# A change to a kernel

A Trainium2 kernel in raw Bass. Each change is traced through the code before it is run; then its result is given, and at the end why.

## The inputs

The reference program's inputs, by name, type and shape:

~~~text
L0_attn_hidden_states: float32 [16, 256, 128]
L0_attn_Wq: float32 [128, 128]
L0_attn_bq: float32 [128]
L0_attn_Wk: float32 [128, 128]
L0_attn_bk: float32 [128]
L0_attn_Wv: float32 [128, 128]
L0_attn_bv: float32 [128]
L0_attn_W1: float32 [128, 128]
L0_attn_b1: float32 [128]
L0_attn_W2: float32 [128, 16]
L0_attn_b2: float32 [16]
L0_ffn_router_w: float32 [32, 128]
L0_ffn_router_bias: float32 [32]
L0_ffn_gate_w: float32 [32, 128, 128]
L0_ffn_up_w: float32 [32, 128, 128]
L0_ffn_down_w: float32 [32, 128, 128]
L0_ffn_sgate_w: float32 [512, 128]
L0_ffn_sup_w: float32 [512, 128]
L0_ffn_sdown_w: float32 [128, 512]
L1_attn_ln1_g: float32 [128]
L1_attn_ln1_b: float32 [128]
L1_attn_ln2_g: float32 [128]
L1_attn_ln2_b: float32 [128]
L1_attn_time_decay: float32 [128]
L1_attn_time_first: float32 [128]
L1_attn_time_mix_k: float32 [128]
L1_attn_time_mix_v: float32 [128]
L1_attn_time_mix_r: float32 [128]
L1_attn_att_Wk: float32 [128, 128]
L1_attn_att_Wv: float32 [128, 128]
L1_attn_att_Wr: float32 [128, 128]
L1_attn_att_Wo: float32 [128, 128]
L1_attn_cm_k: float32 [128]
L1_attn_cm_r: float32 [128]
L1_attn_ffn_Wk: float32 [512, 128]
L1_attn_ffn_Wr: float32 [128, 128]
L1_attn_ffn_Wv: float32 [128, 512]
L1_ffn_shared_w1: float32 [512, 128]
L1_ffn_shared_w2: float32 [128, 512]
L1_ffn_experts_w1: float32 [8, 512, 128]
L1_ffn_experts_w2: float32 [8, 128, 512]
L1_ffn_gate_w: float32 [8, 128]
~~~

## The kernel

This version passes the check below. Parts that the changes do not touch are left out, as marked.

~~~python
import itertools
from contextlib import ExitStack
import numpy as np
import concourse.bass as bass
from concourse import mybir
F32 = mybir.dt.float32
F32R = mybir.dt.float32r
BF16 = mybir.dt.bfloat16
I32 = mybir.dt.int32
ALU = mybir.AluOpType
ACT = mybir.ActivationFunctionType
AX = mybir.AxisListType
P = 128
NB, T = 16, 256
TILES = NB * T // P
GROUPS = 8
TPG = TILES // GROUPS
GW = TPG * P
# ... lines 19 to 38 left out
FROM = 1
# ... lines 40 to 75 left out
def build(nc, a, out):
    top = ExitStack()
    with top:
# ... lines 79 to 119 left out
        sorted_rows = [[nc.dram_tensor(f"e{layer}_xs{i}", (n, P), F32, kind="Internal").ap() for i in range(2)]
                       for layer, n in enumerate((ROWS0, ROWS1))]
        rows_cleared = [nc.alloc_semaphore(f"e{layer}_rows_cleared") for layer in range(2)]
# ... lines 123 to 196 left out
        with ExitStack() as s:
            x_loaded = [semaphore("x_loaded") for _ in range(XPARTS)]
            made = semaphore("constants_made")
            with nc.Block() as block:
                @block.sync
                def _(sp):
                    per = NB // XPARTS
                    for i in range(XPARTS):
                        sp.dma_start(x_tok[:, i * per * T:(i + 1) * per * T].rearrange("p (b u c) -> p b u c", u=TPB, c=P),
# ... lines 206 to 226 left out
def attention0(nc, a, env):
# ... lines 228 to 230 left out
    with phase:
# ... lines 232 to 243 left out
        with ExitStack() as s:
# ... lines 245 to 247 left out
            ps = [s.enter_context(nc.psum_tensor(f"ps{i}", [P, GW], F32)) for i in range(8)]
# ... lines 249 to 276 left out
            down = {"q": ps[5], "k": ps[6]}
            with nc.Block() as block:
                @block.sync
                def _(sp):
                    for n in w:
                        sp.dma_start(w[n][:, :], a[n]).then_inc(weights, 16)
                    for n in b:
                        sp.dma_start(b[n][:, :], a[n]).then_inc(weights, 16)
                    for i, n in enumerate("qk"):
                        sp.dma_start(w_qk[:, i * P:(i + 1) * P], a["W" + n]).then_inc(weights, 16)
                        sp.dma_start(b_qk[:, i * P:(i + 1) * P],
                                     a["b" + n].rearrange("c o -> o c").partition_broadcast(P)).then_inc(weights, 16)
                    sp.wait_ge(cleared, FROM + 4)
                    for r in range(2):
                        sp.dma_start(w2[:, r * HR:r * HR + HEADS], a["W2"]).then_inc(weights, 16)
                        sp.dma_start(b2[r * HR:r * HR + HEADS, :], a["b2"]).then_inc(weights, 16)
                    for rows, done in zip(env["sorted_rows"], env["rows_cleared"]):
                        for x in rows:
                            sp.dma_start(x.rearrange("(p n) c -> p n c", p=P),
# ... lines 296 to 305 left out
                def _(pe):
# ... lines 307 to 335 left out
                    def step(g, u):
# ... lines 337 to 344 left out
                        if not is_at(g, 0):
                            for x in "qk":
                                pe.wait_ge(up_sb[x], FROM + g)
                                pe.wait_ge(pr_sb[x], FROM + g - 1)
                                nc.tensor.matmul(down[x][0:PR, :], w2[:, :], gelu[x][:, :],
# ... lines 350 to 359 left out
                def _(act):
                    for rows, first in ((slice(0, HR), 0), (slice(HR, PR), HR), (slice(PR, P), 0)):
                        nc.scalar.activation(pick[rows, :].rearrange("p (h t) -> p h t", t=P),
                                             ident[rows, first:first + HEADS].unsqueeze(2).broadcast_to(
# ... lines 364 to 395 left out
                def _(dve):
# ... lines 397 to 470 left out
                    def projections(g):
                        for x in "qk":
                            dve.wait_ge(pr_ps[x], FROM + g + 1)
                            nc.vector.tensor_scalar(at(proj[x], g * GW, GW), down[x][0:PR, :], b2[:, :], None,
# ... lines 475 to 762 left out
                                for j in range(TPB):
                                    vo = (j * HEADS + head) * HV
                                    last = nc.tensor.matmul(
                                        pso[ic * 2 + head // HALF][:, o:o + HV],
                                        mask[parity][quad][j][:, h * T + ic * P:h * T + ic * P + P],
                                        vals[parity][:, vo:vo + HV], start=(j == 0 and not signs),
                                        stop=(j == TPB - 1), skip_group_check=True)
                        last.then_inc(masked, 1)
                    def step(b_, parity):
                        now, before = not is_at(b_, NB), not is_at(b_, 0)
                        if now:
                            spread_q(b_, 0)
                        if before:
                            mask_values(b_ - 1, 1 - parity, 0)
                            mask_values(b_ - 1, 1 - parity, 1)
                        if now:
                            spread_q(b_, 2)
                        if before:
                            mask_values(b_ - 1, 1 - parity, 2)
                            mask_values(b_ - 1, 1 - parity, 3)
                        if now:
                            spread_q(b_, 1)
                            spread_q(b_, 3)
                    pipelined(pe, NB, step)
WE0, WE1 = 3 * P, 2 * CH1 * P
BIG = float(2 ** 30)
def routed(nc, a, env, layer):
    x_tok, y_tok, h_tok, ident = (env[n] for n in ("x_tok", "y_tok", "h_tok", "ident"))
    stats, mean, rstd, spread = (env[n] for n in ("stats", "mean", "rstd", "spread"))
    gated = layer == 0
    E, K, SH, WE = ((E0, K0, SH0, WE0), (E1, K1, CH1, WE1))[layer]
    pre = f"e{layer}_"
    LW = E + 8
    NP, PT, GPP = 2, TILES // 2, GROUPS // 2
    PE_COLS = PT * E
    JT = -(-(K * PT + E - 1) // TPG) * TPG
    JQ = JT // TPG
    QUADS = NP * JQ
    ROWS = JT * P
    SU = GROUPS * SH
    XB, YB, GB, LAG = 4, 4, 4 if gated else 8, 9 if gated else 6
    TURN_X, TURN_H, DOWN = 2, 2, 3 if gated else 4
    BEHIND = 2
    TURN_AT = (9, 12, 15, 18)
    AT_TOTALS, AT_RANKS, AT_OWNERS = (17, 19, 22) if gated else (23, 26, 29)
    xs, cleared = env["sorted_rows"][layer], env["rows_cleared"][layer]
    assert ROWS == (ROWS0, ROWS1)[layer]
    ys = [nc.dram_tensor(f"{pre}ys{i}", (ROWS, P), F32, kind="Internal").ap() for i in range(1 if gated else NP)]
    if gated:
# ... lines 812 to 817 stand in the diff
        def bank(name, n=1):
            return s.enter_context(nc.psum_tensor(pre + "ps_" + name, [P, n * GW], F32))
        sem = lambda n: env["semaphore"](pre + n)
        plain = lambda n: env["plain_semaphore"](pre + n)
        SPLIT = (("sgate0", SH * P), ("sup0", SH * P)) if gated else (("sw1", SH * P),)
        w_hi = {n: tb(n + "_hi", c, F32R) for n, c in SPLIT}
        w_lo = {n: tb(n + "_lo", c, F32R) for n, c in SPLIT}
        w_down = tb("w_down", SH * P)
        w_all = tb("w_all", E * WE)
        router, bias = tb("router", E), tb("bias", E) if gated else None
        if gated:
            scale_y, shift_y, shift_x = tb("scale_y", TILES), tb("shift_y", TILES), tb("shift_x", TILES)
        else:
            scale_y, shift_y, shift_x = env["scale_y1"], env["shift_y1"], env["shift_x1"]
        ADDED, SCALED, NORMED = (0, 0, 0) if gated else (GPP, 2, 2)
        logits, left = tb("logits", PT * LW), tb("left", PT * LW)
        best, chosen, total = tb("best", PT * 8), tb("chosen", PT * 8), tb("total", PT)
        mask = tb("mask", PE_COLS, BF16)
        later, ones_bf = tb("later", P, BF16), tb("ones_bf", P, BF16)
        flow, one_row = tb("flow", PE_COLS), tb("one_row", E)
        count, padded, ends, base = (tb(n, E) for n in ("count", "padded", "ends", "base"))
        upto = tb("upto", PE_COLS)
        tile_start, below, owner = tb("tile_start", 1), tb("below", E), tb("owner", 1)
        gates, places = tb("gates", TILES * E), tb("places", TILES * E)
        place8 = tb("place8", TILES * 8)
        rows_of = env["rows_of0"] if gated else tb("rows_of", TILES * K, I32)
        tile_cols = tb("tile_cols", NP * JT, I32, rows=1)
        pick, weight = tb("pick", PE_COLS), env["weight0"] if gated else tb("weight", K * TILES)
        HB, TB = 4, 2 if gated else 3
        hidden, h_turned = ([tb(f"{n}{i}", GW) for i in range(k)] for n, k in (("hidden", HB), ("h_turned", TB)))
        x_rows = [tb(f"x_rows{i}", GW) for i in range(XB)]
        w_stage = x_rows[:len(SPLIT)]
        OWN = 4 if gated else GROUPS
        h_hi, h_lo = ([tb(f"{n}{i}", GW, F32R) for i in range(OWN)] for n in ("h_hi", "h_lo"))
        h_fm = [tb(f"h_fm{i}", GW) for i in range(OWN)]
        with ExitStack() as lent:
            def early(name, dt=F32):
                return [lent.enter_context(nc.sbuf_tensor(f"{pre}{name}{g}", [P, GW], dt)) for g in range(OWN, GROUPS)]
            h_hi, h_lo, h_fm = h_hi + early("h_hi", F32R), h_lo + early("h_lo", F32R), h_fm + early("h_fm")
        y_rows = [tb(f"y_rows{i}", GW) for i in range(YB)]
        got = [tb(f"got{i}", K * P) for i in range(GB)]
        x_turned = [tb(f"x_turned{i}", GW) for i in range(2)]
        L = logits[:, :].rearrange("p (t e) -> p t e", e=LW)
        R = left[:, :].rearrange("p (t e) -> p t e", e=LW)
        B = best[:, :].rearrange("p (t e) -> p t e", e=8)
        C = chosen[:, :].rearrange("p (t e) -> p t e", e=8)
        M = mask[:, :].rearrange("p (t e) -> p t e", e=E)
        G = gates[:, :].rearrange("p (t e) -> p t e", e=E)
# ... lines 866 to 871 left out
        else:
            ps_up, ps_hh, ps_yy = ([bank(f"{n}{i}") for i in range(2)] for n in ("up", "h", "y"))
            ps_x, ps_l = [bank("x")], bank("l")
            ps_t, ps_count, ps_sum = ps_x[0], ps_hh[0], ps_yy
        small, big, staged = map(sem, ("small", "big", "staged"))
        hi_made, lo_made, constants = map(sem, ("hi_made", "lo_made", "constants"))
        y_scaled, y_normed, x_added, x_scaled = map(sem, ("y_scaled", "y_normed", "x_added", "x_scaled"))
        stats_own, root_own, hi_sb, table_read = map(sem, ("stats_own", "root_own", "hi_sb", "table_read"))
        h_ready, fm_ps, fm_sb, lo_sb, logit_ps, logit_sb = map(
            sem, ("h_ready", "fm_ps", "fm_sb", "lo_sb", "logit_ps", "logit_sb"))
        shifted, exped, mask_ready, counted, summed, ranked, placed, owner_ready, owner_ps = map(
            sem, ("shifted", "exped", "mask_ready", "counted", "summed", "ranked", "placed", "owner_ready", "owner_ps"))
        dve_own, gate_ps, up_ps, silu_ready, hidden_ready, sum_ps, sum_out = map(
            sem, ("dve_own", "gate_ps", "up_ps", "silu_ready", "hidden_ready", "sum_ps", "sum_out"))
        scattered = [plain(f"scattered{i}") for i in range(GROUPS)]
        loaded = [sem(f"loaded{i}") for i in range(XB)]
        stored = [sem(f"stored{i}") for i in range(YB)]
        gathered = [plain(f"gathered{i}") for i in range(GB)]
        x_ps, x_sb, first_ps, t_silu, t_hidden, h_ps, h_sb, y_ps, y_sb = map(
            sem, ("x_ps", "x_sb", "first_ps", "t_silu", "t_hidden", "h_ps", "h_sb", "y_ps", "y_sb"))
        combined, own = sem("combined"), sem("own")
        c_loaded = sem("c_loaded") if gated else None
        normed, x_ready = sem("normed"), sem("x_ready")
        x_stats_done = sem("x_stats_done") if gated else sem("out_stored")
        def bank_h(n):
            return ring[3 * (n + TURN_H) % 4] if gated else ps_hh[n % 2]
        def bank_x(n):
            return ring[(3 * (n - TURN_X) + 1) % 4] if gated else ps_x[0]
        def bank_y(n):
            return ring[(3 * (n + DOWN) + 2) % 4] if gated else ps_yy[n % 2]
        def tile(x, t):
            return x[:, t * P:(t + 1) * P]
        def group(x, g):
            return x[:, g * GW:(g + 1) * GW]
        with nc.Block() as block:
            @block.sync
            def _(sp):
                sp.dma_start(router[:, :], a["router" if gated else "gate_w1"]).then_inc(small, 16)
                if gated:
                    sp.dma_start(bias[:, :], a["router_bias"].partition_broadcast(P)).then_inc(small, 16)
                for i, (n, c) in enumerate(SPLIT):
                    sp.dma_start(w_stage[i][:, :], a[n]).then_inc(staged, 16)
                sp.dma_start(w_down[:, :], a["sdown0" if gated else "sw2"]).then_inc(big, 16)
                WC = E // 4 * WE
                for i in range(4):
                    sp.dma_start(w_all[:, i * WC:(i + 1) * WC],
                                 a["w0" if gated else "w1"][:, i * WC:(i + 1) * WC]).then_inc(big, 16)
                if gated:
# ... lines 920 to 941 stand in the diff
                        sp.dma_start(env["out"][g * BPG:(g + 1) * BPG].rearrange("b (u p) c -> p b u c", p=P),
                                     group(x_tok, g).rearrange("p (b u c) -> p b u c", u=TPB, c=P)).then_inc(
                                         x_stats_done, 16)
                    sp.wait_ge(x_stats_done, FROM + 16 * GROUPS)
                else:
                    for i in range(YB):
                        sp.wait_ge(stored[i], FROM + 16 * ((QUADS - 1 - i) // YB + 1))
                    sp.wait_ge(c_loaded, FROM + 16 * len(RWKV_IN))
            @block.gpsimd
            def _(pool):
                nc.gpsimd.memset(ones_bf[:, :], 1.0).then_inc(constants, 1)
                nc.gpsimd.memset(later[:, :], -1.0).then_inc(constants, 1)
                nc.gpsimd.memset(one_row[:, :], 1.0).then_inc(constants, 1)
                flow3 = flow[:, :].rearrange("p (e t) -> p e t", t=PT)
                nc.gpsimd.memset(flow3[:, :, 0:1], 0.0).then_inc(constants, 1)
                nc.gpsimd.memset(flow3[:, :, 1:PT], 1.0).then_inc(constants, 1)
                nc.gpsimd.iota(tile_start[:, 0:1], pattern=[[P * P, 1]], base=0, channel_multiplier=P,
                               allow_small_or_imprecise_dtypes=True).then_inc(constants, 1)
                pool.wait_ge(constants, FROM + 6)
                nc.gpsimd.affine_select(out=later[:, :], in_=later[:, :], compare_op=ALU.is_ge, fill=0.0, base=0,
                                        pattern=[[-1, P]], channel_multiplier=1).then_inc(constants, 1)
                for i, (n, c) in enumerate(SPLIT):
                    pool.wait_ge(staged, FROM + 16 * len(SPLIT))
                    nc.gpsimd.tensor_copy(w_hi[n][:, :], w_stage[i][:, :]).then_inc(hi_made, 1)
                    pool.wait_ge(hi_made, FROM + i + 1)
                    nc.gpsimd.tensor_tensor(w_lo[n][:, :], w_stage[i][:, :], w_hi[n][:, :].bitcast(F32),
                                            ALU.subtract).then_inc(lo_made, 1)
                if gated:
                    env["renew_semaphores"](pool)
                pool.wait_ge(cleared, 16 * NP)
                for part in range(NP):
                    pool.wait_ge(placed, FROM + part + 1)
                    for t in range(part * PT, (part + 1) * PT):
                        for k in range(K):
                            nc.gpsimd.indirect_dma_start(
                                out=xs[part], out_offset=bass.IndirectOffsetOnAxis(ap=rows_of[:, t * K + k:t * K + k + 1], axis=0),
                                in_=tile(h_tok, t), in_offset=None, bounds_check=ROWS - 1).then_inc(scattered[t // TPG], 16)
                        if (t + 1) * K % 8 == 0:
                            pool.wait_ge(scattered[t // TPG], 16 * K * (t % TPG + 1))
                for part in range(OVER):
                    last = (part + 1) * JQ
                    for i in range(YB):
                        pool.wait_ge(stored[i], FROM + 16 * ((last - 1 - i) // YB + 1))
                    for t in range(part * PT, (part + 1) * PT):
                        if t >= GB:
                            pool.wait_ge(combined, FROM + t - GB + 1)
                        for k in range(K):
                            nc.gpsimd.indirect_dma_start(
                                out=got[t % GB][:, k * P:(k + 1) * P], out_offset=None, in_=ys[part],
                                in_offset=bass.IndirectOffsetOnAxis(ap=rows_of[:, t * K + k:t * K + k + 1], axis=0),
                                bounds_check=ROWS - 1).then_inc(gathered[t % GB], 16)
            @block.tensor
            def _(pe):
# ... lines 995 to 1030 left out
                def shared_first(n):
                    g, i = divmod(n, SH)
# ... lines 1033 to 1042 left out
                def shared_second(n):
                    g, i = divmod(n, SH)
# ... lines 1045 to 1048 left out
                    pe.wait_ge(hidden_ready, FROM + n + 1)
                    for t in range(TPG):
                        last = nc.tensor.matmul(ps_sum[g % len(ps_sum)][:, t * P:(t + 1) * P],
                                                hidden[n % HB][:, t * P:(t + 1) * P], w_down[:, i * P:(i + 1) * P],
                                                start=(i == 0 and t == 0), stop=(i == SH - 1), skip_group_check=True)
                    last.then_inc(sum_ps, 1)
                def unit(n):
                    shared_first(n)
                    if n >= BEHIND:
                        shared_second(n - BEHIND)
                for g in range(GPP + 1):
                    if g < GPP:
                        turn(g)
                    if g:
                        route(g - 1)
                if gated:
                    turn(GPP)
                    turn(GPP + 1)
                    totals(0)
                    ranks(0)
                    owners(0)
                    for g in range(GPP, GROUPS):
                        if g >= GPP + 2:
                            turn(g)
                        route(g)
                else:
                    totals(0)
                    unit(0)
                    ranks(0)
                    unit(1)
                    owners(0)
                for n in range(0 if gated else 2, SU):
                    unit(n)
                    if not gated and n in TURN_AT:
                        turn(GPP + TURN_AT.index(n))
                    if not gated and n - 2 in TURN_AT:
                        route(GPP + TURN_AT.index(n - 2))
                    if n == AT_TOTALS:
                        totals(1)
                    if n == AT_RANKS:
                        ranks(1)
                    if n == AT_OWNERS:
                        owners(1)
                for n in range(SU - BEHIND, SU):
                    shared_second(n)
                pe.wait_ge(sum_out, FROM + GROUPS)
                cols = [[pe.alloc_register(f"{pre}col{i}_{t}") for t in range(TPG)] for i in range(4)]
                top = (E - 1) * WE
# ... lines 1097 to 1103 stand in the diff
                        o = slice(t * P, (t + 1) * P)
                        last = nc.tensor.transpose(bank_x(q)[:, o], x_rows[q % XB][:, o], ident[:, :])
                    last.then_inc(x_ps, 1)
                def gate_up(n):
                    pe.reg_load(cols[n % 4], tile_cols[0:1, n * TPG:(n + 1) * TPG])
                    pe.wait_ge(x_sb, FROM + n + 1)
                    pe.wait_ge(t_hidden, FROM + max(n - 1, 0))
                    for t in range(TPG):
                        col = pe.snap(cols[n % 4][t], min_val=0, max_val=top)
                        last = nc.tensor.matmul(ps_gu[n % 2][:, t * 2 * P:(t + 1) * 2 * P],
                                                x_turned[n % 2][:, t * P:(t + 1) * P], at(w_all, col, 2 * P),
                                                start=True, stop=True)
                    last.then_inc(first_ps, 1)
                def turn_h(n):
                    pe.wait_ge(t_hidden, FROM + n + 1)
                    pe.wait_ge(y_sb, FROM + max(n + TURN_H - 1 - DOWN, 0))
                    for t in range(TPG):
                        o = slice(t * P, (t + 1) * P)
                        last = nc.tensor.transpose(bank_h(n)[:, o], hidden[n % HB][:, o], ident[:, :])
# ... lines 1123 to 1129 stand in the diff
                        last = nc.tensor.matmul(bank_y(n)[:, o], h_turned[n % TB][:, o], at(w_all, col + 2 * P, P),
                                                start=True, stop=True)
                    last.then_inc(y_ps, 1)
                def up_wide(n):
                    q, t = divmod(n, TPG)
                    if t == 0:
                        pe.reg_load(cols[q % 2], tile_cols[0:1, n:n + TPG])
                        pe.wait_ge(x_sb, FROM + q + 1)
                    pe.wait_ge(t_hidden, FROM + max(n - 1, 0))
                    col = pe.snap(cols[q % 2][t], min_val=0, max_val=top)
                    nc.tensor.matmul(ps_up[n % 2][:, :], x_turned[q % 2][:, t * P:(t + 1) * P], at(w_all, col, CH1 * P),
                                     start=True, stop=True).then_inc(first_ps, 1)
                def turn_wide(n):
                    pe.wait_ge(t_hidden, FROM + n + 1)
                    pe.wait_ge(h_sb, FROM + max(n - 1, 0))
                    for i in range(CH1):
                        o = slice(i * P, (i + 1) * P)
                        last = nc.tensor.transpose(bank_h(n)[:, o], hidden[n % HB][:, o], ident[:, :])
                    last.then_inc(h_ps, 1)
                def down_wide(n):
                    q, t = divmod(n, TPG)
                    pe.wait_ge(h_sb, FROM + n + 1)
                    if t == 0:
                        pe.wait_ge(y_sb, FROM + max(q - 1, 0))
                    for i in range(CH1):
                        col = pe.snap(cols[q % 2][t], min_val=0, max_val=top)
                        last = nc.tensor.matmul(bank_y(q)[:, t * P:(t + 1) * P], h_turned[n % TB][:, i * P:(i + 1) * P],
# ... lines 1157 to 1175 stand in the diff
                        if 0 <= n - TURN_H < QUADS * TPG:
                            turn_wide(n - TURN_H)
                        if n % TPG == 1 and n // TPG + 1 < QUADS:
                            turn_x(n // TPG + 1)
                        if n >= DOWN:
# ... lines 1181 to 1188 stand in the diff
            @block.scalar
            def _(act):
                def norm_y(g):
                    act.wait_ge(y_scaled, FROM + 1)
                    for t in range(g * TPG, (g + 1) * TPG):
                        last = nc.scalar.activation(tile(y_tok, t), tile(y_tok, t), ACT.Identity,
                                                    bias=shift_y[:, t:t + 1], scale=scale_y[:, t:t + 1])
                    last.then_inc(y_normed, 1)
                def norm_x(g):
                    if g // 2 >= SCALED:
                        act.wait_ge(x_scaled, FROM + g // 2 + 1 - SCALED)
                    for t in range(g * TPG, (g + 1) * TPG):
                        last = nc.scalar.activation(tile(h_tok, t), tile(x_tok, t), ACT.Identity,
                                                    bias=shift_x[:, t:t + 1], scale=rstd[:, t:t + 1])
                    last.then_inc(h_ready, 1)
                def turned(g):
                    act.wait_ge(fm_ps, FROM + g + 1)
                    nc.scalar.activation(h_fm[g][:, :], ps_t[:, :], ACT.Copy).then_inc(fm_sb, 1)
                def high(g):
                    act.wait_ge(fm_sb, FROM + g + 1)
                    nc.scalar.activation(h_hi[g][:, :], h_fm[g][:, :], ACT.Copy).then_inc(hi_sb, 1)
                def exps(part):
                    act.wait_ge(shifted, FROM + part + 1)
                    dst = G[:, part * PT:(part + 1) * PT]
                    nc.scalar.activation(dst, dst, ACT.Exp).then_inc(exped, 1)
                def shared(n):
                    if gated:
                        act.wait_ge(gate_ps, FROM + n + 1)
                        act.wait_ge(sum_ps, FROM + max(n - HB + 1, 0))
                        nc.scalar.activation(hidden[n % HB][:, :], ps_gu[n % 2][:, 0:GW], ACT.Silu).then_inc(silu_ready, 1)
                    else:
                        act.wait_ge(up_ps, FROM + n + 1)
                        act.wait_ge(sum_ps, FROM + max(n - HB + 1, 0))
                        nc.scalar.activation(hidden[n % HB][:, :], ps_up[n % 2][:, :], ACT.Silu).then_inc(hidden_ready, 1)
                if gated:
                    for g in range(GPP + 2):
                        norm_y(g)
                    norm_x(0)
                else:
                    norm_x(2)
                for g in range(GPP):
                    if g + 1 < GPP and g + 1 > NORMED:
                        norm_x(g + 1)
                    turned(g)
                if gated:
                    norm_x(GPP)
                    norm_x(GPP + 1)
                    turned(GPP)
# ... lines 1237 to 1241 left out
                        norm_y(g)
                    for g in range(GPP + 2, GROUPS):
                        norm_x(g)
                        turned(g)
                        high(g)
                    for n in range(SU):
                        shared(n)
                        if n == 4:
                            exps(1)
                else:
                    for g in range(GPP):
                        high(g)
                    norm_y(GPP)
                    norm_y(GPP + 1)
                    exps(0)
                    for n in range(SU):
                        shared(n)
                        if n < 2:
                            norm_y(GPP + 2 + n)
                        if n + 2 in TURN_AT:
                            norm_x(GPP + TURN_AT.index(n + 2))
                        if n in TURN_AT:
                            turned(GPP + TURN_AT.index(n))
                            high(GPP + TURN_AT.index(n))
                        if n == 21:
                            exps(1)
                act.wait_ge(hidden_ready, FROM + SU)
                act.wait_ge(sum_ps, FROM + SU)
                def x_out(q):
                    act.wait_ge(x_ps, FROM + q + 1)
                    act.wait_ge(first_ps, FROM + max(q - 1, 0) * (1 if gated else TPG))
                    nc.scalar.activation(x_turned[q % 2][:, :], bank_x(q)[:, :], ACT.Copy).then_inc(x_sb, 1)
                def silu_out(n):
                    act.wait_ge(first_ps, FROM + n + 1)
                    if gated:
                        act.wait_ge(h_ps, FROM + max(n - HB + 1, 0))
                        nc.scalar.activation(hidden[n % HB][:, :].rearrange("p (t c) -> p t c", c=P),
                                             ps_gu[n % 2][:, :].rearrange("p (t c) -> p t c", c=2 * P)[:, :, 0:P],
                                             ACT.Silu).then_inc(t_silu, 1)
                    else:
                        act.wait_ge(h_ps, FROM + max(n - HB + 1, 0))
                        nc.scalar.activation(hidden[n % HB][:, :], ps_up[n % 2][:, :], ACT.Silu).then_inc(t_hidden, 1)
                def h_out(n):
                    act.wait_ge(h_ps, FROM + n + 1)
                    act.wait_ge(y_ps, FROM + max(n - TB + 1, 0))
                    nc.scalar.activation(h_turned[n % TB][:, :], bank_h(n)[:, :],
                                         ACT.Copy).then_inc(h_sb, 1)
                def y_out(q):
                    act.wait_ge(y_ps, FROM + q + 1)
# ... lines 1291 to 1308 stand in the diff
                    if n >= TURN_H:
                        h_out(n - TURN_H)
                    if n % TPG == 1 and n // TPG + 1 < QUADS:
                        x_out(n // TPG + 1)
            @block.vector
            def _(dve):
                c = Chain(dve, dve_own)
                cs, cr = Chain(dve, stats_own), Chain(dve, root_own)
                def add_x(g):
                    dve.wait_ge(y_normed, FROM + g + 1 - ADDED)
                    nc.vector.tensor_tensor(group(x_tok, g), group(x_tok, g), group(y_tok, g), ALU.add).then_inc(x_added, 1)
                    yield
                    dve.wait_ge(x_added, FROM + g + 1 - ADDED)
                    for t in range(g * TPG, (g + 1) * TPG):
                        cs.mark(nc.vector.bn_stats(stats[:, t * 6:t * 6 + 6], tile(x_tok, t)))
                        yield
                def x_scales(pair):
                    t0, t1 = 2 * pair * TPG, 2 * (pair + 1) * TPG
                    own_var, own_tmp = rstd[:, t0:t1], spread[:, t0:t1]
                    cs.wait()
                    yield from env["merge_steps"](cr, stats[:, t0 * 6:t1 * 6], mean[:, t0:t1], own_var, own_tmp, P // 2)
                    cr.mark(nc.vector.tensor_scalar(own_tmp, own_var, 1.0 / P, LN_EPS, ALU.mult, ALU.add))
                    yield
                    cr.wait()
                    yield from env["inverse_root_steps"](cr, rstd[:, t0:t1], own_tmp, env["root_tmp"][:, t0:t1])
                    nc.vector.scalar_tensor_tensor(shift_x[:, t0:t1], mean[:, t0:t1], -1.0, rstd[:, t0:t1], ALU.mult,
                                                   ALU.mult).then_inc(x_scaled, 1)
                def adds(*which):
                    for g in which:
                        yield from add_x(g)
                def split(g):
                    dve.wait_ge(hi_sb, FROM + g + 1)
                    nc.vector.tensor_tensor(h_lo[g][:, :], h_fm[g][:, :], h_hi[g][:, :].bitcast(F32),
                                            ALU.subtract).then_inc(lo_sb, 1)
                def logits_in(part):
                    dve.wait_ge(logit_ps, FROM + (part + 1) * GPP)
                    src = ps_l[:, 0:PE_COLS].rearrange("p (t e) -> p t e", e=E)
                    if gated:
                        ins = nc.vector.tensor_tensor(L[:, :, 0:E], src, bias[:, :].unsqueeze(1).broadcast_to([P, PT, E]),
                                                      ALU.add)
                    else:
                        ins = nc.vector.tensor_copy(L[:, :, 0:E], src)
                    ins.then_inc(logit_sb, 1)
                    dve.wait_ge(logit_sb, FROM + part + 1)
                def choose(part):
                    t0, t1 = part * PT, (part + 1) * PT
                    g = G[:, t0:t1]
                    logits_in(part)
                    yield
                    for t in range(PT):
# ... lines 1359 to 1362 left out
                    first = B[:, :, 0:1].broadcast_to([P, PT, E])
                    nc.vector.tensor_tensor(g, L[:, :, 0:E], first, ALU.subtract).then_inc(shifted, 1)
                    c.link(nc.vector.tensor_copy(C[:, :, 0:K], B[:, :, 0:K]))
                    for t in range(PT):
# ... lines 1367 to 1372 left out
                def shares(part):
                    g = G[:, part * PT:(part + 1) * PT]
# ... lines 1375 to 1379 left out
                    c.link(nc.vector.tensor_tensor(g, g, total[:, :].unsqueeze(2).broadcast_to([P, PT, E]), ALU.mult))
                def bases(part):
                    dve.wait_ge(counted, FROM + part + 1)
                    here = ps_count[:, 0:PE_COLS]
                    tot = here.rearrange("p (e t) -> p e t", t=PT)
# ... lines 1385 to 1392 left out
                def place(part):
                    t0, t1 = part * PT, (part + 1) * PT
# ... lines 1395 to 1397 left out
                    c.link(nc.vector.tensor_tensor(PL[:, t0:t1], upto[:, :].rearrange("p (e t) -> p t e", t=PT), rank, ALU.add))
# ... lines 1399 to 1402 left out
                    c.link(nc.vector.tensor_scalar(rows_of[:, t0 * K:t1 * K].rearrange("p (t k) -> p t k", k=K),
                                                   P8[:, t0:t1, 0:K], -1.0, None, ALU.add))
# ... lines 1405 to 1412 left out
                def weigh(part):
                    t0, t1 = part * PT, (part + 1) * PT
                    g = G[:, t0:t1]
                    pick3 = pick[:, :].rearrange("p (t e) -> p t e", e=E)
                    for k in range(K):
                        c.link(nc.vector.tensor_tensor(pick3, PL[:, t0:t1], P8[:, t0:t1, k:k + 1].broadcast_to([P, PT, E]),
# ... lines 1419 to 1505 left out
                def combine(t):
                    dve.wait_ge(gathered[t % GB], 16 * K * (t // GB + 1))
                    y = tile(y_tok, t)
                    for k in range(K):
# ... lines 1510 to 1512 left out
                        if k < K - 1:
# ... lines 1514 to 1554 left out
                def y_out(q):
                    dve.wait_ge(y_ps, FROM + (q + 1) * TPG)
                    if q >= YB:
                        dve.wait_ge(stored[q % YB], FROM + 16 * (q // YB))
                    nc.vector.tensor_copy(y_rows[q % YB][:, :], bank_y(q)[:, :]).then_inc(y_sb, 1)
                dve.wait_ge(sum_out, FROM + GROUPS)
                steps = QUADS + DOWN if gated else QUADS * TPG + DOWN
                for n in range(steps):
                    if gated:
                        if n < QUADS:
                            hidden_out(n)
                        advance(6)
                    elif n >= DOWN and (n - DOWN) % TPG == TPG - 1:
                        y_out((n - DOWN) // TPG)
# ... lines 1569 to 1574 left out
                late = [t for t in range(OVER * PT) if t not in map(combine_slot, range(steps))]
# ... lines 1576 to 1579 left out
                if gated:
                    dve.wait_ge(x_stats_done, FROM + PT)
def rwkv(nc, a, env):
# ... lines 1583 to 1588 left out
    with ExitStack() as s:
# ... lines 1590 to 1622 left out
        GPP, PT, GB = GROUPS // 2, TILES // 2, 2 * TPG
# ... lines 1624 to 1632 left out
        loaded, derived, chain0, scaled1 = map(sem, ("loaded", "derived", "chain0", "scaled1"))
# ... lines 1634 to 1653 left out
        with nc.Block() as block:
            @block.sync
            def _(sp):
                for n in ("ffn_Wk", "ffn_Wv"):
                    sp.dma_start(mats[n][:, :], a[n]).then_inc(loaded, 16)
                sp.wait_ge(loaded, FROM + 32)
            @block.vector
            def _(dve):
# ... lines 1662 to 1790 left out
                def gathered_in(j):
                    g = GPP + j
                    for t in range(g * TPG, (g + 1) * TPG):
                        dve.wait_ge(gathered[t % GB], 16 * K0 * ((t - PT) // GB + 1))
# ... lines 1795 to 1830 left out
                def front_y():
                    dve.wait_ge(stats_done, FROM + PT)
                    yield from front_root(stats[:, 0:PT * 6], mean[:, 0:PT], scale_y1[:, 0:PT], spread[:, 0:PT],
                                          shift_y1[:, 0:PT], front_scaled, slice(0, PT))
                def front_x(half):
                    t0, t1 = half * PT // 2, (half + 1) * PT // 2
# ... lines 1837 to 1849 left out
                def second_stream(n):
                    if 0 <= n - 1 < GPP:
                        yield from tail_added(n - 1)
                    if n in (2, 4):
                        yield from row_scales(PT + (n - 2) * TPG, PT + n * TPG)
# ... lines 1855 to 1991 left out
            def _(pool):
                for t in range(PT, TILES):
                    if t - PT >= GB:
                        pool.wait_ge(combined, FROM + ((t - PT - GB) // TPG + 1) * TPG)
# ... lines 1996 to 2002 left out
            def _(pe):
# ... lines 2004 to 2051 left out
                for n in range(GROUPS + 2):
# ... lines 2053 to 2056 left out
                    if n == 2:
                        pe.wait_ge(loaded, FROM + 32)
# ... lines 2059 to 2067 left out
def laid_out(d):
# ... lines 2069 to 2077 left out
    gate, up, down = (f("L0_ffn_" + n).transpose(2, 0, 1) for n in ("gate_w", "up_w", "down_w"))
    w["w0"] = np.concatenate([gate, up, down], axis=2).reshape(P, -1)
# ... lines 2080 to 2091 left out
    first = f("L1_ffn_experts_w1").transpose(2, 0, 1)
    second = f("L1_ffn_experts_w2").reshape(E1, P, CH1, P).transpose(3, 0, 2, 1).reshape(P, E1, -1)
    w["w1"] = np.concatenate([first, second], axis=2).reshape(P, -1)
# ... lines 2095 to 2105 left out
~~~

## The check

Each version is built for the chip and then run in the instruction-level simulator with its race detector on. The run must end, and the outputs must be finite and agree with the reference within bounds. A version can fail by a data race, a semaphore race, a deadlock, NaN or inf, wrong values, a read of memory that it has not written, or a refusal by the build. The simulator fills memory that was never written with NaN and refuses most reads of bytes that still belong to an earlier tile. The race detector takes semaphore waits and drains, with what follows from them, as order. Queue order serves between TensorE's matmuls and transposes, except in the row-tile case below; on another engine it does not order a compute instruction's write after an earlier compute instruction's read, whatever the distance. It also counts as data races, when nothing orders them, two engines on one PSUM bank and 32-partition quadrant, reads included; two matmuls from different row tiles of one tiling mode into one bank and quadrant; and two Pool instructions in which different Q7 cores both read or both write the same 16 partitions, the cores being counted from each operand's start partition. A wait on an engine's compute instruction covers its earlier compute instructions. Most reads of SBUF or PSUM bytes last written under another tensor's name are refused, padding included.

## Change 1, to the kernel above

~~~diff
--- before.py
+++ after.py
@@ -812,6 +812,7 @@
         assert ROWS == ROWS0
         ys.append(env["ys0"])
     OVER = NP - 1 if gated else NP
+    RUNS = ((0, JQ), (JQ, QUADS)) if gated else ((0, QUADS),)
     with ExitStack() as s:
         def tb(name, cols, dt=F32, rows=P):
             return s.enter_context(nc.sbuf_tensor(pre + name, [rows, cols], dt))
@@ -920,22 +921,26 @@
                     for n in RWKV_IN:
                         sp.dma_start(env["c_in"][n][:, :], a[n]).then_inc(c_loaded, 16)
                 sp.wait_ge(lo_made, FROM + len(SPLIT))
-                for n in range(QUADS + LAG):
-                    if n < QUADS:
-                        part, q = divmod(n, JQ)
-                        if q == 0:
-                            for g in range(part * GPP, (part + 1) * GPP):
-                                sp.wait_ge(scattered[g], 16 * TPG * K)
-                        if n >= XB:
-                            sp.wait_ge(x_ps, FROM + n - XB + 1)
-                        sp.dma_start(x_rows[n % XB][:, :].rearrange("p (t c) -> p t c", c=P),
-                                     xs[part][q * GW:(q + 1) * GW].rearrange("(t p) c -> p t c", p=P)).then_inc(
-                                         loaded[n % XB], 16)
-                    if n >= LAG:
-                        m = n - LAG
-                        sp.wait_ge(y_sb, FROM + m + 1)
-                        sp.dma_start(ys[m // JQ][m % JQ * GW:(m % JQ + 1) * GW].rearrange("(t p) c -> p t c", p=P),
-                                     y_rows[m % YB][:, :].rearrange("p (t c) -> p t c", c=P)).then_inc(stored[m % YB], 16)
+                def load(n):
+                    part, q = divmod(n, JQ)
+                    if q == 0:
+                        for g in range(part * GPP, (part + 1) * GPP):
+                            sp.wait_ge(scattered[g], 16 * TPG * K)
+                    if n >= XB:
+                        sp.wait_ge(x_ps, FROM + n - XB + 1)
+                    sp.dma_start(x_rows[n % XB][:, :].rearrange("p (t c) -> p t c", c=P),
+                                 xs[part][q * GW:(q + 1) * GW].rearrange("(t p) c -> p t c", p=P)).then_inc(
+                                     loaded[n % XB], 16)
+                def store(m):
+                    sp.wait_ge(y_sb, FROM + m + 1)
+                    sp.dma_start(ys[m // JQ][m % JQ * GW:(m % JQ + 1) * GW].rearrange("(t p) c -> p t c", p=P),
+                                 y_rows[m % YB][:, :].rearrange("p (t c) -> p t c", c=P)).then_inc(stored[m % YB], 16)
+                for first, end in RUNS:
+                    for n in range(first, end + LAG):
+                        if n < end:
+                            load(n)
+                        if n - LAG >= first:
+                            store(n - LAG)
                 if not gated:
                     for g in range(GROUPS):
                         sp.wait_ge(x_ready, FROM + g + 1)
@@ -1097,7 +1102,7 @@
                 def turn_x(q):
                     pe.wait_ge(loaded[q % XB], FROM + 16 * (q // XB + 1))
                     if gated:
-                        pe.wait_ge(h_sb, FROM + max(q - TURN_X - TURN_H, 0))
+                        pe.wait_ge(y_sb if q == JQ else h_sb, FROM + (q if q == JQ else max(q - TURN_X - TURN_H, 0)))
                     else:
                         pe.wait_ge(x_sb, FROM + q)
                     for t in range(TPG):
@@ -1123,7 +1128,7 @@
                     last.then_inc(h_ps, 1)
                 def down(n):
                     pe.wait_ge(h_sb, FROM + n + 1)
-                    pe.wait_ge(x_sb, FROM + min(n + DOWN + TURN_X, QUADS))
+                    pe.wait_ge(x_sb, FROM + min(n + DOWN + TURN_X, (n // JQ + 1) * JQ))
                     for t in range(TPG):
                         o = slice(t * P, (t + 1) * P)
                         col = pe.snap(cols[n % 4][t], min_val=0, max_val=top)
@@ -1157,19 +1162,21 @@
                                                 at(w_all, col + (CH1 + i) * P, P), start=(i == 0), stop=(i == CH1 - 1),
                                                 skip_group_check=True)
                     last.then_inc(y_ps, 1)
-                turn_x(0)
                 if gated:
-                    turn_x(1)
-                    for n in range(QUADS + DOWN):
-                        if n < QUADS:
-                            gate_up(n)
-                        if 0 <= n - TURN_H < QUADS:
-                            turn_h(n - TURN_H)
-                        if n + TURN_X < QUADS:
-                            turn_x(n + TURN_X)
-                        if n >= DOWN:
-                            down(n - DOWN)
+                    for first, end in RUNS:
+                        for q in range(first, first + TURN_X):
+                            turn_x(q)
+                        for n in range(first, end + DOWN):
+                            if n < end:
+                                gate_up(n)
+                            if first <= n - TURN_H < end:
+                                turn_h(n - TURN_H)
+                            if n + TURN_X < end:
+                                turn_x(n + TURN_X)
+                            if n - DOWN >= first:
+                                down(n - DOWN)
                 else:
+                    turn_x(0)
                     for n in range(QUADS * TPG + DOWN):
                         if n < QUADS * TPG:
                             up_wide(n)
@@ -1181,8 +1188,8 @@
                             down_wide(n - DOWN)
             def combine_slot(n):
                 if gated:
-                    trio, i = divmod(n - JQ - 7, 3)
-                    return 2 * trio + i if trio >= 0 and i < 2 else None
+                    trio, i = divmod(n - JQ - 2, 3)
+                    return 2 * trio + i if trio >= 0 and i < 2 and 2 * trio + i < PT else None
                 part, i = divmod(n, JT)
                 i -= 12
                 return (part - 1) * PT + i if part and 0 <= i < PT else None
@@ -1291,18 +1298,20 @@
                     if q >= YB:
                         act.wait_ge(stored[q % YB], FROM + 16 * (q // YB))
                     nc.scalar.activation(y_rows[q % YB][:, :], bank_y(q)[:, :], ACT.Copy).then_inc(y_sb, 1)
-                x_out(0)
-                if gated:
-                    x_out(1)
-                    for n in range(QUADS + DOWN):
-                        if n < QUADS:
+                for first, end in RUNS if gated else ():
+                    for q in range(first, first + TURN_X):
+                        x_out(q)
+                    for n in range(first, end + DOWN):
+                        if n < end:
                             silu_out(n)
-                        if 0 <= n - TURN_H < QUADS:
+                        if first <= n - TURN_H < end:
                             h_out(n - TURN_H)
-                        if n + TURN_X < QUADS:
+                        if n + TURN_X < end:
                             x_out(n + TURN_X)
-                        if n >= DOWN:
+                        if n - DOWN >= first:
                             y_out(n - DOWN)
+                if not gated:
+                    x_out(0)
                 for n in range(0 if gated else QUADS * TPG + TURN_H):
                     if n < QUADS * TPG:
                         silu_out(n)
~~~

### Trace

1. The diff, hunk by hunk.
 - `RUNS` is new: `((0, JQ), (JQ, QUADS))` when gated, `((0, QUADS),)` otherwise.
 - SP: the load/store loop becomes `load(n)` and `store(m)`, run once per entry of `RUNS`. It touches `x_rows`, `y_rows`, `loaded`, `stored`, `x_ps` and `y_sb`.
 - PE `turn_x`: at `q == JQ` the gated wait is on `y_sb`, value `FROM + JQ`, in place of `h_sb`. It guards a bank of `ring`.
 - PE `down`: the cap on the `x_sb` wait becomes the end of the run.
 - PE driver: the gated pipeline drains after quad JQ-1 and refills. `turn_x(0)` moves into both branches.
 - `combine_slot`: 7 becomes 2, with a limit `< PT`. It touches `got`, `y_tok` and `gathered`.
 - ACT driver: the same run structure as PE.

2. SP, gated, with LAG = 9, XB = YB = 4. Run 0 has n = 0..JQ+8. It issues load(0)..load(JQ-1) and store(0)..store(JQ-1). Run 1 starts with `load(JQ)`, and its first store is JQ, at n = JQ+9. Does every quad still get one load and one store? `if n < end` and `if n - LAG >= first` give JQ of each per run, in the old order within each kind. The counts `16 * (q // XB + 1)` and `16 * (q // YB)` therefore still match. In the ungated case the single run reproduces the old loop exactly.

3. Can SP block itself? `load(n)` waits for `x_ps` n-3, so for turn_x(n-4). PE reaches that at iteration n-6, after down(n-10). ACT needs `stored` for quad q-4 before y_out(q), so y_out(n-10) needs store(n-14), which SP issued at trip n-5. No cycle inside a run. At the boundary load(JQ) now comes after store(JQ-1), which needs `y_sb` JQ. PE's run 0 ends with down(JQ-1), and nothing in it needs a part-1 load. In `down`, n = JQ-1 waits for `x_sb` `min(JQ+4, JQ)` = JQ, which ACT's x_out(JQ-1) meets. The old cap would have asked for more x_out than run 0 has; the new cap closes that.

4. Bank rotation. In iteration n the slots are: turn_h(n-2) at 3n, turn_x(n+2) at 3n+1, down(n-3) at 3n+2, all modulo 4. The steady guards are turn_h → `y_sb` n-4, turn_x → `h_sb` n-2, down → `x_sb` n+2. Each names the occupant four slots back.

5. Tail of run 0, where turn_x slots are empty. Which occupant is then older?
 - down(JQ-5), slot 3JQ-4: previous is turn_x(JQ-1), slot 3JQ-8. The wait is `x_sb` JQ. Covered.
 - down(JQ-4), slot 3JQ-1: the slot four back is empty, so the occupant is turn_h(JQ-5), slot 3JQ-9. down waits for `h_sb` JQ-3. Covered.
 - down(JQ-3), down(JQ-2) and down(JQ-1): the occupants are turn_h(JQ-4), turn_h(JQ-3) and turn_h(JQ-2). `pe.wait_ge(h_sb, FROM + n + 1)` covers each.
 - turn_h(JQ-1), slot 3JQ+3: the occupant is down(JQ-4). Its wait is `y_sb` JQ-3. Covered.

6. Head of run 1. turn_x(JQ) has slot 3JQ-5, so bank 3JQ+3, last held by turn_h(JQ-1). It waits for `y_sb` `FROM + JQ`, so y_out(JQ-1) has completed. Semaphore completion on ACT covers its earlier instructions, so all x, h and y reads of run 0 are over and all four banks are free.
 - turn_x(JQ+1): bank 3JQ+2, free. turn_x(JQ+2): bank 3JQ+1, free. turn_x(JQ+3): bank 3JQ, free. The `h_sb` waits JQ-3, JQ-2 and JQ-1 are already met.
 - turn_h(JQ), iteration JQ+2: slot 3JQ+6, bank 3JQ+2, holding turn_x(JQ+1). Its own wait, `y_sb` JQ-2, does not name x. Is the ACT read ordered? gate_up(JQ+1) earlier on PE waited for `x_sb` JQ+2. Closed.
 - turn_x(JQ+4): bank 3JQ+3, holding turn_x(JQ). gate_up(JQ) waited for `x_sb` JQ+1. Closed.
 - turn_h(JQ+1): bank 3JQ+1, holding turn_x(JQ+2). gate_up(JQ+2) waited for JQ+3. Closed.
 - turn_x(JQ+5): bank 3JQ+2, holding turn_h(JQ). It waits for `h_sb` JQ+1. Closed.
 - down(JQ): bank 3JQ+3, holding turn_x(JQ+4). It waits for `x_sb` JQ+5. Closed.
 - turn_h(JQ+2): bank 3JQ, holding turn_x(JQ+3). gate_up(JQ+3) waited. Closed.
 From there the steady guards hold, and run 1's tail is run 0's tail with the cap 2·JQ. The Trainium skill's PSUM page makes two engines on one bank and quadrant an error, reads included; no pair here is unordered.

7. SBUF rings over the boundary. x_out(JQ) writes `x_turned[JQ % 2]` after `first_ps` JQ-1, so gate_up(JQ-2) has read it. x_out(JQ+1) waits for `first_ps` JQ. `hidden` keeps `h_ps` n-3. `h_turned` keeps `y_ps` n-1. `x_rows` keeps `x_ps` n-3. `cols[n % 4]` is reloaded by gate_up(n) after down(n-4), since down(n-4) stands in iteration n-1. At the boundary every down of run 0 is issued before gate_up(JQ).

8. Progress at the boundary: PE waits at turn_x(JQ) for ACT's y_out(JQ-1). That needs down(JQ-1) and store(JQ-5), both earlier on their queues. ACT then waits in x_out(JQ) for PE. PE's transpose needs load(JQ), which follows store(JQ-1), which needs the same `y_sb`. Vector waits in hidden_out(JQ) for new work. No cycle.

9. `combine_slot`: combine(0) now falls at Vector step JQ+2, combine(1) at JQ+3, none at JQ+4, combine(2) at JQ+5. combine(0) waits for `gathered[0]`. Pool issues those gathers after all `stored` counts of part 0. Could that need Vector progress beyond JQ+2? store(JQ-1) is issued before load(JQ) and its inputs come from hidden_out up to JQ-1, already issued. The part-1 scatters before it on Pool need `placed` 2. The body of that placing is partly left out, but turn_x(JQ) already needs those scatters before hidden_out(JQ). Not a deadlock. With the old SP order the earlier slot would have waited for a store behind later loads; the drained order removes that.

10. Does `combine` arriving five steps earlier meet unready `weight0` or `y_tok`? `dve.wait_ge(sum_out, FROM + GROUPS)` precedes the loop for `y_tok`. The work behind `advance(6)` and lines 1569 to 1574 is left out, so when `weight` is ready is not visible. By JQ+2 the background has advanced through the whole first run. The slots give each t once, the limit stops t at 15, and `late` takes what remains, computed from the same function. Pool's reuse of `got` follows `combined` t-GB+1 in t order, which the slots preserve.

11. Ungated paths: `turn_x(0)` is in the `else`, `x_out(0)` is under `if not gated`, and `turn_x` keeps `x_sb`. `for first, end in RUNS if gated else ()` parses as a conditional iterable. No memory is added.

12. Weighing: the riskiest new access is the refill of the ring by turn_x(JQ) to turn_x(JQ+3). The wait on `y_sb` at `FROM + JQ` closes it, and gate_up's `x_sb` waits close the following turn_h. The remaining doubt lies in the unprinted Vector lines around the earlier combine. The forecast is that the version passes.

Verdict before the run: it passes the check (chance of passing: 85 in 100).

### Result

The version passed the check. It also gave the right result on a Trainium2 chip.

## Why change 1 passed

A near version deadlocked:

~~~text
DeadlockException: Deadlock detected!
simulate(): machine quiescent with 17 timeline(s) still parked — deadlock:
  core 0 I-9624: parked on SemWait { wait: SyncWait { sync_type: semaphore, id: 228, ant_name: Some("e0_gathered0_126"), wait_mode: sem_ge_imm, wait_value: Some(320), wait_reg: None }, receive_overhead_ns: 7 }
  core 0 I-9652: parked on SemWait { wait: SyncWait { sync_type: semaphore, id: 97, ant_name: Some("barrier_Pool_Activation_PE_DVE_SP_release"), wait_mode: sem_ge_imm, wait_value: Some(1), wait_reg: None }, receive_overhead_ns: 4 }
[cut]
~~~

From that version to this one:

~~~diff
--- before.py
+++ after.py
@@ -1190,5 +1190,5 @@
                 if gated:
                     trio, i = divmod(n - JQ - 2, 3)
-                    return 2 * trio + i if trio >= 0 and i < 2 else None
+                    return 2 * trio + i if trio >= 0 and i < 2 and 2 * trio + i < PT else None
                 part, i = divmod(n, JT)
                 i -= 12
~~~

The schedule could most easily break in `combine_slot`. With `TILES` 32, `PT` is 16, and the gated phase has `OVER` = `NP - 1` = 1. Its Pool loop `for part in range(OVER)` therefore gathers only tiles 0 to 15. Each `gathered[i]` receives four of those tiles, 16 * K apiece.

Moving the offset from 7 to 2 starts the combines five steps earlier, while the Vector loop still runs to `n` = 2 * JQ + 2. `n - JQ - 2` then reaches JQ, where the old form stopped at JQ - 5. Once it reaches 24, trio 8 gives t = 16. `2 * trio + i < PT` returns None there.

The near version lacks that term. Its message shows a wait on `e0_gathered0` for 320. This fits `16 * K * (t // GB + 1)` with t = 16, GB = 4 and K = 4, against 256 that four tiles can supply; K is not printed, so the match is likely rather than certain. The barrier waits are likely consequences. The rule comes from the code: a wait may ask only for increments that some instruction issues.

The refill of the ring is sound too. `turn_x` at `q == JQ` waits for `y_sb` at `FROM + JQ`, which covers all of run 0's bank reads.

The trace in hindsight. The forecast was right. Step 9 placed the combines and step 10 closed the slot range: "the limit stops t at 15", which is PT - 1. It did not say that tile 16 has no gather in this phase, so the term's need went untested. Steps 4 to 6 hold on recount: slots 3n, 3n+1 and 3n+2, and the refill banks 3JQ+3, 3JQ+2, 3JQ+1 and 3JQ. 

Steps 9 and 10 rested partly on left-out Vector lines, for the part-1 placing and for `weight`. The pass settles in the simulator, and the right result on the chip supports, that these were ready in time.

To carry over. When a slot formula for deferred work starts earlier in an unchanged loop, compute its largest index at the last trip and compare it with the items whose DMAs this phase issues and with the semaphore total they can reach.
